# A change to a kernel

A Trainium2 kernel in raw Bass. Each change is traced through the code before it is run; then its result is given, and at the end why.

## The kernel

This version passes the check below. Parts that the changes do not touch are left out, as marked.

~~~python
from contextlib import ExitStack
import concourse.bass as bass
from concourse import mybir
P = 128
D = 64
TPC = 8
CE = P * TPC
U = 8
LEAD = 4
HOTS = 4
KEPT = 2
KRING = 6
EARLY = (2, 3)
GT = 10
XG = 42
NEG = -1.0e30
BIG = 1.0e30
TOP = 96
SB = 256
TG = 30
GE = P * TG
KF = 5
PC = 7
JP = TG // 2
# ... lines 25 to 30 stand in the diff
AX = mybir.AxisListType.X
class Step:
    def __init__(self, sem):
        self.sem, self.before = sem, 0
    def at(self, g):
        return self.before + g + 1
def gnn_kernel(nc, a, out):
    N, E = a["x"].shape[0], a["src"].shape[0]
    def loop(eng, start, end):
        return nc.Fori(start, end, engines=bass.OrderedEngineSet([eng.engine]), hint_back_edge=True)
    C = -(-E // CE)
    NG = -(-(N + P) // (2 * P * GT)) * 2
    NT = NG * GT
    NPAD = NT * P
    FULL, TAIL = N // P, N % P
    HALF = C // 2
    TWICE = C * CE - E
    assert C % 2 == 0 and C * KEPT % TPC == 0 and HALF <= P and TWICE % TPC == 0 and TAIL and E >= CE and (C - 1) * CE < E
    DUP = TWICE // TPC
    NGR = -(-E // GE)
    NSB = -(-N // SB)
    TWICE_G = NGR * GE - E
    assert NGR % 2 and NSB % 2 and NSB // 2 == 24 and E >= GE
    with ExitStack() as ctx:
        def sb(name, shape, dt=F32):
            return ctx.enter_context(nc.sbuf_tensor(name, shape, dt))
        def sem(name):
            return ctx.enter_context(nc.semaphore(name))
        def dram(name, shape, dt=F32):
            return nc.dram_tensor(name, shape, dt, kind="Internal").ap()
        msg_src = dram("msg_src", (NPAD, D))
# ... lines 62 to 67 stand in the diff
        iota_kept = dram("iota_kept", (1, JP * (NSB + P) * 2), BF16)
        rec_f = dram("rec_f", (NGR, P, TG))
        srow = dram("srow", (NGR, NSB * P), BF16)
        dcol = dram("dcol", (NGR, P, NSB))
        pair_rows = dram("pair_rows", (NSB, 2, NGR * P), BF16)
        bcol = dram("bcol", (P, NGR * NSB))
        soft = dram("soft", (NPAD, D + 2))
        QUADS = C * KEPT // TPC
        kept_rows = dram("kept_rows", (C, P, KEPT * D))
        soft_dst = dram("soft_dst", (NPAD, 1))
        X = sb("X", [P, NT, D])
        acc = sb("acc", [P, NPAD])
        keep = sb("keep", [P, NT * D])
# ... lines 81 to 86 stand in the diff
        lower = sb("lower", [P, P])
        trash = sb("trash", [P, 1])
        small = sb("small", [P, 32])
        gbase = sb("gbase", [P, NGR])
        gbase0 = sb("gbase0", [P, NGR])
        gbase_i = sb("gbase_i", [1, NGR], I32)
        gstate = sb("gstate", [P, 16])
        cmax = sb("cmax", [P, NSB])
# ... lines 95 to 104 left out
        iota_p1 = sb("iota_p1", [P, 2])
# ... lines 106 to 121 left out
        rdeg = sb("rdeg", [P, NT])
        ps = ctx.enter_context(nc.psum_tensor("ps", [P, 8, 512], F32))
        edge_cols = ExitStack()
        dstf = edge_cols.enter_context(nc.sbuf_tensor("dstf", [P, C, TPC], F32))
        srci = edge_cols.enter_context(nc.sbuf_tensor("srci", [P, C, TPC], I32))
        s_held = sem("held")
        def hold(eng):
            eng.sem_inc(s_held, 1)
        def bc(v, shape):
            return v.broadcast_to(shape)
        ld = sem("loads")
        loads, index_loads = [], []
        ld_index, ld_weights, ld_groups, records_saved = sem("index_loads"), sem("weight_loads"), sem("group_loads"), sem("records_saved")
        def col(v):
            return v.rearrange("(a b) -> a b", b=1)
        def row(v):
# ... lines 138 to 140 left out
        s_z = sem("zeroed")
        with nc.Block() as block:
# ... lines 143 to 180 left out
            s_i = sem("iotas")
            @block.gpsimd
            def _(pool):
                pool.memset(ident[:], 0.0).then_inc(s_i, 1)
# ... lines 185 to 197 left out
                pool.iota(iota_p1[:], [[P, 2]], base=1, channel_multiplier=1, allow_small_or_imprecise_dtypes=True).then_inc(s_i, 1)
# ... lines 199 to 206 left out
            def _(dve):
                dve.memset(X[:, FULL:NT, :], 0.0).then_inc(s_z, 1)
# ... lines 209 to 220 left out
                dve.tensor_copy(ident_b[:], ident[:]).then_inc(s_z, 1)
# ... lines 222 to 225 left out
        s_ones = sem("ones_row")
        out_sem = [[sem(f"rows_out{k}_{s}") for s in range(2)] for k in range(2)]
# ... lines 228 to 250 left out
        def phase(name, take, plan, rows, early=None, counting=None):
            with ExitStack() as scratch:
                used = []
                def pair(n, shape):
                    return [scratch.enter_context(nc.sbuf_tensor(f"{name}_{n}{k}", shape, F32)) for k in range(2)]
# ... lines 256 to 264 left out
                def done(ins, step):
                    if step not in steps:
                        steps[step] = Step(sem("node_" + step))
                    if step not in used:
                        used.append(step)
                    ins.then_inc(steps[step].sem, 1)
                def after(eng, step, g, back=0):
                    if step not in steps:
                        steps[step] = Step(sem("node_" + step))
                    if not (isinstance(g, int) and g < back):
                        eng.wait_ge(steps[step].sem, steps[step].at(g - back))
# ... lines 276 to 278 left out
                def store(k):
                    table, buf, cols, step, _ = rows[k]
                    def f(sp, g, s, turn):
                        after(sp, step, g)
                        hold(sp)
                        with nc.allow_non_contiguous_dma("a column of scores"):
                            sp.dma_start(node_rows(table, g), group_of(T, g)[:, :, 0:cols] if buf == "T" else src_of[buf][s][:, :, 0:cols]).then_inc(out_sem[k][s], 16)
# ... lines 286 to 308 left out
                    done(dve.tensor_tensor(tN[s][:], tN[s][:], group_of(keepN, g), ALU.add), "pre")
# ... lines 310 to 329 left out
                    done(dve.tensor_tensor(tN[s][:], tN[s][:], group_of(keepN, g), ALU.add), "pre")
# ... lines 331 to 530 left out
                if take in ("prop", "sage1", "sage2"):
                    @block.gpsimd
                    def _(pool):
                        for g in range(NG):
                            nodes = slice(g * (GT * P), (g + 1) * (GT * P))
                            if take != "prop":
                                after(pool, "sums", g)
                            done(pool.memset(acc[0:TOP, nodes], 0.0), "zeroed")
                            if take == "sage2":
                                done(pool.memset(acc[TOP:TOP + 1, nodes], NEG), "no_max")
# ... lines 541 to 545 left out
        s_acc0 = sem("acc_zeroed")
        gathered = [sem(f"gathered{k}") for k in range(U)]
        stored = [sem(f"kept_stored{k}") for k in range(KRING)]
        s_const, n_const = sem("constant_columns"), [0]
        s_next = sem("next_bases")
        n_next = [0]
        def zero_records():
            half = REC0 + 3300
            with nc.Block() as block:
                @block.vector
                def _(dve):
                    dve.memset(acc[:, REC0:half], 0.0).then_inc(s_acc0, 1)
                @block.gpsimd
                def _(pool):
                    pool.memset(acc[:, half:REC1], 0.0).then_inc(s_acc0, 1)
                    pool.memset(acc[:, DST0:DST1], 0.0).then_inc(s_acc0, 1)
        def move_bases(dve, to_start):
            if to_start:
                dve.tensor_copy(base_bc[:], base0[:]).then_inc(s_next, 1)
            else:
# ... lines 566 to 574 stand in the diff
                kept_in = [scope.enter_context(nc.semaphore(f"{name}_kept{h}")) for h in range(U if kept else 0)]
                FETCHED = TPC - kept
                def buf(n, shape, dt=F32, k=2):
                    return [scope.enter_context(nc.sbuf_tensor(f"{name}_{n}{i}", shape, dt)) for i in range(k)]
                B = {"G": buf("G", [P, TPC, cols], k=U), "idx": buf("idx", [P, TPC], I32, k=U),
                     "OH": buf("OH", [P, TPC, P], k=HOTS), "drel": buf("drel", [P, TPC])}
                if win_table is not None:
# ... lines 582 to 590 stand in the diff
                        if "msg" in B:
                            for m in B["msg"]:
                                dve.memset(m[:, :, D:D + 1], 1.0).then_inc(s_const, 1)
                            n_const[0] += len(B["msg"])
                            dve.wait_ge(s_const, n_const[0])
                        move_bases(dve, True)
                rounds = nc.values_load(rounds_i[0:1, 0:1], min_val=1, max_val=NT)
                with nc.Fori(0, rounds) as r:
                    def at(c, back=0):
                        return c + (1 + U - back)
                    def chunks(eng, *stages):
                        def iteration(i, k, hi):
                            for lag, body in stages:
                                s = k - lag
                                if s < hi and not (isinstance(i, int) and i * U + s < 0):
                                    body((i * U) + s, s % U, i + (s // U + 1), isinstance(i, int) and i * U + s == C - 1)
                        for k in range(U):
                            iteration(0, k, U)
                        with loop(eng, 1, C // U) as i:
                            for k in range(U):
                                iteration(i, k, U)
                        for k in range(C % U + max(lag for lag, _ in stages)):
                            iteration(C // U, k, C % U)
                    def wait_gather(eng, h, turn):
                        if kept:
                            eng.wait_ge(kept_in[h], turn * 16)
                        eng.wait_ge(gathered[h], turn * (16 * FETCHED))
                    def wait_loads(eng, h, turn):
                        eng.wait_ge(loaded[h % 2], turn * (U // 2 * load_inc) + (h // 2 + 1 - U // 2) * load_inc)
                    K = dict(S=S, B=B, at=at, rows_user=rows_user, oh_user=oh_user, wait_gather=wait_gather, wait_loads=wait_loads, chunks=chunks)
                    def run(eng, key):
                        chunks(eng, *[(lag, lambda c, h, turn, last, f=f: f(K, eng, c, h, turn)) for lag, f in programs[key]])
                    def gather(eng, c, h, turn):
                        eng.wait_ge(S[rows_user], at(c, U))
                        eng.wait_ge(S["idx"], at(c))
                        hold(eng)
                        for j in range(FETCHED):
                            if j % 2 == 0 and paces[j // 2]:
                                user, back = paces[j // 2]
                                if not (isinstance(c, int) and at(c, back) <= 0):
                                    eng.wait_ge(S[user], at(c, back))
                                    hold(eng)
                            gather_tile(eng, h, j)
                    def gather_tile(eng, h, j):
                        eng.indirect_dma_start(B["G"][h][:, j, :], None, src_table, bass.IndirectOffsetOnAxis(
                            ap=B["idx"][h][:, j:j + 1], axis=0)).then_inc(gathered[h], 16)
                    with nc.Block() as block:
                        if load_inc:
                            @block.sync
                            def _(sp):
                                def body(c, h, turn, last):
                                    b = h % 2
                                    if win_table is not None:
                                        first = sp.value_load(base_i[0:1, bass.ds(c, 1)], min_val=0, max_val=N)
                                        sp.wait_ge(S[win_user], at(c, 2))
                                        hold(sp)
                                        with nc.allow_non_contiguous_dma("a window's column"):
                                            sp.dma_start(B["win"][b][:], win_table[bass.ds(first, P), 0:wcols]).then_inc(loaded[b], 16)
                                    if edges:
                                        sp.wait_ge(S["edge_turned"], at(c, 2))
                                        hold(sp)
# ... lines 652 to 657 stand in the diff
                                    sp.dma_start(B["G"][h][:, FETCHED:TPC, :].rearrange("p j d -> p (j d)"), kept_rows[bass.ds(c, 1)].rearrange("o p n -> p (o n)")).then_inc(kept_in[h], 16)
                                chunks(sp, *([(0, load_kept)] if kept else []), (2, body))
                        @block.gpsimd
                        def _(eng):
                            chunks(eng, (0, lambda c, h, turn, last: gather(eng, c, h, turn)))
                        @block.vector
                        def _(dve):
                            for s in S.values():
                                dve.sem_inc(s, U)
                            run(dve, "dve")
                            dve.wait_ge(S[last_stage], at(C - 1))
# ... lines 669 to 675 left out
                    with nc.Block() as block:
                        @block.gpsimd
                        def _(eng):
                            landed = [(C // U + (k < C % U)) * (16 * FETCHED) for k in range(U)]
# ... lines 680 to 683 left out
                        def _(sp):
                            for s in [*S.values(), *loaded, *kept_in, s_held]:
# ... lines 686 to 688 left out
        def wide(v, m):
            return v.rearrange("p (j o) -> p j o", o=1).broadcast_to([P, TPC, m])
        iota_all = iota_f[:].rearrange("p (o n) -> p o n", o=1).broadcast_to([P, TPC, P])
        banks = lambda b: ps[:, b:b + 2, :].rearrange("p b q -> p (b q)").rearrange("p (j n) -> p j n", n=P)
        def one_hot(K, dve, c, h, turn):
            S, B, at, b = K["S"], K["B"], K["at"], h % 2
            dve.tensor_scalar(B["drel"][b][:], cols_of(dstf, c), base_bc[:, bass.ds(c, 1)], None, ALU.subtract).then_inc(S["drel"], 1)
            dve.wait_ge(S[K["oh_user"]], at(c, HOTS))
            dve.wait_ge(S["drel"], at(c))
            dve.tensor_tensor(B["OH"][h % HOTS][:], iota_all, wide(B["drel"][b][:], P), ALU.is_equal).then_inc(S["oh"], 1)
        def copy_indices(K, act, c, h, turn):
            S, B, at = K["S"], K["B"], K["at"]
            act.wait_ge(S[K["rows_user"]], at(c, U))
            hold(act)
            act.activation(B["idx"][h][:], cols_of(srci, c), ACT.Copy).then_inc(S["idx"], 1)
        def turn_one_hot(K, pe, c, h, turn):
            S, B, at, b = K["S"], K["B"], K["at"], h % 2
            pe.wait_ge(S["oh"], at(c))
            pe.wait_ge(S["oht"], at(c, 1))
# ... lines 708 to 718 stand in the diff
            for j in range(TPC):
                ins = pe.matmul(ps[0:m, 6 + h % 2, 0:P], rows(j), B["OH"][h % HOTS][:, j, :], start=(j == 0), stop=(j == TPC - 1))
            ins.then_inc(S["sums"], 1)
        def add_sums(K, dve, m, c, h):
            S, at = K["S"], K["at"]
            first = dve.value_load(base_i[0:1, bass.ds(c, 1)], min_val=0, max_val=N)
            dve.wait_ge(S["sums"], at(c))
            dve.wait_ge(S["acc"], at(c, 1))
            w = acc[0:m, bass.ds(first, P)]
            dve.tensor_tensor(w, w, ps[0:m, 6 + h % 2, 0:P], ALU.add).then_inc(S["acc"], 1)
# ... lines 729 to 736 stand in the diff
            dve.wait_ge(S["wp_rest"], at(c))
            dve.tensor_copy(mid, B["wrest"][b][:]).then_inc(S["wp_mid"], 1)
            dve.wait_ge(S["wp_mid"], at(c))
            dve.tensor_tensor(lo, B["wrest"][b][:], mid, ALU.subtract).then_inc(S["wp_lo"], 1)
        def msg_dve(K, dve, c, h, turn):
            S, B, at, b = K["S"], K["B"], K["at"], h % 2
            dve.wait_ge(S["pre"], at(c))
            dve.wait_ge(S["sums"], at(c, 2))
            K["wait_gather"](dve, h, turn)
            dve.tensor_tensor(B["msg"][b][:, :, 0:D], ps[:, 4 + b, :].rearrange("p (j d) -> p j d", d=D), B["G"][h][:], ALU.add).then_inc(S["summed"], 1)
# ... lines 747 to 755 stand in the diff
            act.wait_ge(S["summed"], at(c))
# ... lines 757 to 763 stand in the diff
            for q in range(TPC // 2):
                ins = pe.transpose(banks(2)[:, q, :], B["edge"][b][:, 2 * q:2 * q + 2, :].rearrange("p j d -> p (j d)"), ident[:])
            ins.then_inc(S["edge_turned"], 1)
        def msg_pe(K, pe, c, h, turn):
            S, B, at, b = K["S"], K["B"], K["at"], h % 2
            pe.wait_ge(S["edgeT"], at(c))
            pe.wait_ge(S["oht"], at(c))
            pe.wait_ge(S["wp_lo"], at(c))
            pe.wait_ge(S["summed"], at(c, 2))
            for q in range(TPC // 2):
                pe.matmul(ps[:, 4 + b, 2 * q * D:(2 * q + 2) * D], B["edgeT"][b][:, q, :], w_edge[:], start=True, stop=False)
                for j in (2 * q, 2 * q + 1):
                    for k in range(3):
                        ins = pe.matmul(ps[:, 4 + b, j * D:(j + 1) * D], B["OHT"][b][:, j, :], B["winp"][b][:, k * D:(k + 1) * D],
                                        start=False, stop=(k == 2 and j % 2 == 1))
            ins.then_inc(S["pre"], 1)
        def msg_pe_sum(K, pe, c, h, turn):
            S, B, at, b = K["S"], K["B"], K["at"], h % 2
            pe.wait_ge(S["msg"], at(c))
            sum_by_node(K, pe, lambda j: B["msg"][b][:, j, :], D + 1, c, h)
        def by_group(v, lo, n):
            return v[lo:lo + n * GE].rearrange("(g p j) -> p g j", p=P, j=TG)
        REC0, REC1, KEPT0 = C * TPC, C * TPC + NGR * KF * TG // 2, 4 * C * TPC + 3 * C + NT
        DST0 = KEPT0 + 2 * NGR * TG
        DST1 = DST0 + NGR * TG
        def in_acc(lo, dt=F32):
            return acc[:, lo:lo + NGR * TG].bitcast(dt).rearrange("p (g j) -> p g j", j=TG)
        g_src_i, g_dst_i, g_ew, g_ew2, g_dst = in_acc(REC0, I32), in_acc(REC0 + NGR * TG, I32), in_acc(KEPT0), in_acc(KEPT0 + NGR * TG), in_acc(DST0)
        recs = acc[:, REC0:REC1].bitcast(BF16).rearrange("p (g k j) -> p g k j", k=KF, j=TG)
        kept_G = [acc[:, lo:lo + TPC * D].rearrange("p (j d) -> p j d", d=D) for lo in (REC1, DST1, DST1 + TPC * D, KEPT0, KEPT0 + TPC * D, KEPT0 + 2 * TPC * D)]
        assert REC1 + TPC * D <= 4 * C * TPC and DST1 + 2 * TPC * D <= NPAD
        def store_kept(pool, q):
            pool.wait_ge(gathered[q % KRING], (q // KRING + 1) * (16 * TPC))
            per = TPC // KEPT
            pool.dma_start(kept_rows[q * per:(q + 1) * per].rearrange("c p n -> p c n"), kept_G[q % KRING].rearrange("p (c j) d -> p c (j d)", j=KEPT)).then_inc(stored[q % KRING], 16)
        def gather_kept(pool, lo, hi):
            for q in range(lo, hi):
                if q >= KRING:
                    pool.wait_ge(stored[q % KRING], (q // KRING) * 16)
                for t in range(TPC):
                    c, j = q * (TPC // KEPT) + t // KEPT, TPC - KEPT + t % KEPT
                    pool.indirect_dma_start(kept_G[q % KRING][:, t, :], None, msg_src, bass.IndirectOffsetOnAxis(
# ... lines 806 to 808 left out
        def group_setup():
            with ExitStack() as scope:
                def buf(n, shape, dt=F32):
                    return scope.enter_context(nc.sbuf_tensor("g_" + n, shape, dt))
# ... lines 813 to 816 left out
                made, cut, turned, plus, weighed = (scope.enter_context(nc.semaphore("g_" + n)) for n in ("made", "cut", "turned", "plus", "weighed"))
# ... lines 818 to 899 left out
        def need(eng, sem, value):
            if not (isinstance(value, int) and value <= 0):
                eng.wait_ge(sem, value)
        def clear_beside(pool):
            for lo, hi in ((0, REC0), (REC1 + TPC * D, KEPT0), (KEPT0 + 3 * TPC * D, DST0), (DST1 + 2 * TPC * D, NPAD)):
                pool.memset(acc[:, lo:hi], 0.0).then_inc(s_acc0, 1)
        def finish_kept(pool):
# ... lines 907 to 911 left out
            pool.memset(acc[:, REC1:REC1 + TPC * D], 0.0).then_inc(s_acc0, 1)
            pool.memset(acc[:, DST1:DST1 + 2 * TPC * D], 0.0).then_inc(s_acc0, 1)
            pool.memset(acc[:, KEPT0:KEPT0 + 3 * TPC * D], 0.0).then_inc(s_acc0, 1)
            pool.inc_swdge_sem(gathered[0:KRING], [n * (16 * TPC) for n in count], mode="sub")
        def build_slots(name, groups, depth, final):
            with ExitStack() as scope:
                S = {n: scope.enter_context(nc.semaphore(f"{name}_{n}")) for n in
                     "oh fields tot tots carry cnt most prod rank dlo off inside late slot ohslot routed base ids turned rows".split()}
                iota_in = scope.enter_context(nc.semaphore(f"{name}_iota_in"))
                loaded = [scope.enter_context(nc.semaphore(f"{name}_loaded{k}")) for k in range(depth)]
                left = [scope.enter_context(nc.semaphore(f"{name}_left{k}")) for k in range(depth)]
                def buf(n, shape, dt=F32, k=depth):
                    return [scope.enter_context(nc.sbuf_tensor(f"{name}_{n}{i}", shape, dt)) for i in range(k)]
# ... lines 925 to 929 left out
                oh, carry, totS = buf("oh", [P, JP, NSB, 2], BF16), buf("carry", [TG, JP, NSB, 2], BF16), buf("totS", [TG, NSB, 2], BF16)
# ... lines 931 to 938 left out
                def at(g, back=0):
                    return g + (1 + depth - back)
                def every(eng, *stages):
# ... lines 942 to 958 left out
                def sp_body(sp, g, b, turn):
                    sp.wait_ge(S["fields"], at(g, depth))
                    hold(sp)
                    sp.dma_start(recb[b][:].rearrange("p k j -> p (k j)"), rec_b[bass.ds(g, 1)].rearrange("o p n -> p (o n)")).then_inc(loaded[b], 16)
                    sp.dma_start(recf[b][:], rec_f[bass.ds(g, 1)].rearrange("o p n -> p (o n)")).then_inc(loaded[b], 16)
# ... lines 964 to 972 left out
                def dve_body(dve, g, b, turn):
# ... lines 974 to 978 left out
                    else:
                        field, target = lambda k: recb[b][:, k, :], recf[b][:]
                        dve.wait_ge(loaded[b], (turn + 1) * 32)
                    dve.tensor_tensor(oh[b][:], iota_s[:], over_s(field(0), NSB), ALU.is_equal).then_inc(S["oh"], 1)
# ... lines 983 to 985 left out
                    dve.wait_ge(S["oh"], at(g))
# ... lines 987 to 1008 left out
                    dve.tensor_tensor(ohslot[b][:], iota_slot[:], over_s(slot[b][:], P), ALU.is_equal).then_inc(S["ohslot"], 1)
# ... lines 1010 to 1012 left out
                def act_body(act, g, b, turn):
                    act.wait_ge(S["tot"], at(g))
                    act.wait_ge(S["carry"], at(g, depth))
                    act.activation(totS[b][:], ps[0:TG, 0, 0:NSB].rearrange("p (s o) -> p s o", o=1).broadcast_to([TG, NSB, 2]), ACT.Copy).then_inc(S["tots"], 1)
                def act_store(act, g, b, turn):
# ... lines 1018 to 1020 left out
                    act.activation(ids[b][:], ps[:, 4 + b, 0:2 * NSB], ACT.Copy).then_inc(S["ids"], 1)
                def act_rows(act, g, b, turn):
                    act.wait_ge(S["turned"], at(g))
                    act.wait_ge(left[b], turn * 80 + 80)
                    act.activation(rows[b][:], ps[0:2 * NSB, 6, 0:P // 2].bitcast(BF16), ACT.Copy).then_inc(S["rows"], 1)
                def pe_body(pe, g, b, turn):
                    pe.wait_ge(S["oh"], at(g))
# ... lines 1028 to 1051 left out
                with nc.Block() as block:
                    @block.sync
                    def _(sp):
# ... lines 1055 to 1060 left out
                        else:
                            with nc.allow_non_contiguous_dma("a row for every partition"):
                                sp.dma_start(flat(iota_s[:]), by_block.broadcast_to([P, JP * NSB * 2])).then_inc(iota_in, 16)
                                sp.dma_start(flat(iota_slot[:]), by_slot.broadcast_to([P, JP * P * 2])).then_inc(iota_in, 16)
# ... lines 1065 to 1178 left out
        def att_slots():
            with ExitStack() as scope:
                S = {n: scope.enter_context(nc.semaphore(f"att_{n}")) for n in
                     "block ohT flip0 flip1 ohs0 ohs1 gathered taken prod dot guard recip sim pos neg weight v hi rest mid lo summed red added".split()}
                rows_in = [scope.enter_context(nc.semaphore(f"att_rows_in{k}")) for k in range(4)]
                win_in = [scope.enter_context(nc.semaphore(f"att_win_in{k}")) for k in range(QS)]
                cols_in = scope.enter_context(nc.semaphore("att_cols_in"))
# ... lines 1186 to 1191 left out
                with nc.Fori(0, rounds) as r:
                    with ExitStack() as inner:
                        def buf(n, shape, dt=F32, k=2):
                            return [inner.enter_context(nc.sbuf_tensor(f"att_{n}{i}", shape, dt)) for i in range(k)]
# ... lines 1196 to 1207 left out
                        def sp_load(sp, i, s):
# ... lines 1209 to 1211 left out
                            sp.dma_start(rows[s % 4][:, :, 0:m * P], pair_rows[bass.ds(b, 1), :, q * PC * P:(q * PC + m) * P].broadcast_to([P, 2, m * P])).then_inc(rows_in[s % 4], 16)
# ... lines 1213 to 1216 left out
                        def act_block(act, b, k):
# ... lines 1218 to 1223 left out
                            act.activation(own[k][:, 1, :], base[:, :, one].rearrange("p g o -> p (g o)"), ACT.Copy, scale=coef[:, 11:12]).then_inc(S["block"], 1)
# ... lines 1225 to 1228 left out
                        def act_take(act, i, s):
# ... lines 1230 to 1232 left out
                            act.activation(C_[s % 4][:, 0:m, :], ps[:, 2 + s % 2, 0:m * W65].rearrange("p (c d) -> p c d", d=W65), ACT.Copy).then_inc(S["taken"], 1)
# ... lines 1234 to 1237 left out
                        def act_one_hots(act, i, s):
# ... lines 1239 to 1241 left out
                            act.activation(ohs[s % 4][:, 0:HALVES, :], turned(0, HALVES), ACT.Copy).then_inc(S["ohs0"], 1)
                            if m > HALVES:
                                act.wait_ge(S["flip1"], seconds(b, q) + 1)
                                act.activation(ohs[s % 4][:, HALVES:m, :], turned(1, m - HALVES), ACT.Copy).then_inc(S["ohs1"], 1)
                        def act_hi(act, i, s):
# ... lines 1247 to 1249 left out
                            act.activation(Vp[s % 4][:, 0:m, 0:D], V[s % 4][:, 0:m, :], ACT.Copy).then_inc(S["hi"], 1)
                        def act_mid(act, i, s):
                            b, q, n, m = place(i, s)
                            act.wait_ge(S["rest"], n + 1)
                            act.activation(Vp[s % 4][:, 0:m, D:2 * D], V[s % 4][:, 0:m, :], ACT.Copy).then_inc(S["mid"], 1)
# ... lines 1255 to 1310 left out
                        def dve_add(dve, i, s):
# ... lines 1312 to 1314 left out
                            dve.wait_ge(S["summed"], n + 1)
# ... lines 1316 to 1351 left out
                        def pe_sum(pe, i, s):
# ... lines 1353 to 1362 left out
                            ins.then_inc(S["summed"], 1)
# ... lines 1364 to 1388 left out
        def slot_sums(name):
            with ExitStack() as scope:
                S = {n: scope.enter_context(nc.semaphore(f"{name}_{n}")) for n in "ohT ohd gathered taken summed red turned added coff coh csum cadd".split()}
                chunk_in = gathered[0:2]
                rows_in = [scope.enter_context(nc.semaphore(f"{name}_rows_in{k}")) for k in range(RING)]
                cols_in = [scope.enter_context(nc.semaphore(f"{name}_cols_in{k}")) for k in range(2)]
# ... lines 1395 to 1405 left out
                with nc.Fori(0, rounds) as r:
                    with ExitStack() as inner:
                        def buf(n, shape, dt=F32, k=2):
                            return [inner.enter_context(nc.sbuf_tensor(f"{name}_{n}{i}", shape, dt)) for i in range(k)]
# ... lines 1410 to 1417 left out
                        def sp_load(sp, i, s):
# ... lines 1419 to 1423 left out
                            if q % BATCH == 0:
# ... lines 1425 to 1427 left out
                                sp.dma_start(rows[ring][:, 0:w], srow[bass.ds(g, 1), 2 * q * P:2 * q * P + w].broadcast_to([P, w])).then_inc(rows_in[ring], 16)
# ... lines 1429 to 1443 left out
                        def dve_reduce(dve, i, s):
# ... lines 1445 to 1448 left out
                            dve.wait_ge(S["summed"], n + 1)
# ... lines 1450 to 1467 left out
                        def dve_chunk(dve, i, s):
# ... lines 1469 to 1472 left out
                            dve.tensor_scalar(chunk_off[k][:], chunk_dst[:, bass.ds(n, 1), :].rearrange("p o j -> p (o j)"), base_bc[:, bass.ds(n + (C - XG), 1)], None, ALU.subtract).then_inc(S["coff"], 1)
# ... lines 1474 to 1476 left out
                            dve.tensor_tensor(chunk_oh[k][:], chunk_iota[:], pairs, ALU.is_equal).then_inc(S["coh"], 1)
# ... lines 1478 to 1501 left out
                        def act_take(act, i, s):
# ... lines 1503 to 1505 left out
                            act.activation(G[s % RING][:, 0:m, :], ps[:, s % RING, 0:m * 3 * D].rearrange("p (c n) -> p c n", c=m), ACT.Copy).then_inc(S["taken"], 1)
# ... lines 1507 to 1518 left out
                        def pe_sum(pe, i, s):
# ... lines 1520 to 1528 left out
                            ins.then_inc(S["summed"], 1)
# ... lines 1530 to 1571 left out
        def soft_act_prep(K, act, c, h, turn):
            S, B, at, b = K["S"], K["B"], K["at"], h % 2
            act.wait_ge(S["oh_turned"], at(c))
# ... lines 1575 to 1577 left out
            act.activation(B["OHT"][b][:], banks(0), ACT.Copy).then_inc(S["oht"], 1)
        def soft_act_ratio(K, act, c, h, turn):
            S, B, at, b = K["S"], K["B"], K["at"], h % 2
            act.wait_ge(S["em"], at(c))
            act.activation(B["Q"][b][:, 0:TOP], B["q"][b][:, 7:8].broadcast_to([P, TOP]), ACT.Exp).then_inc(S["ratio"], 1)
# ... lines 1583 to 1586 left out
        def soft_pe_spread(K, pe, c, h, turn):
            S, B, at, b = K["S"], K["B"], K["at"], h % 2
            pe.wait_ge(S["em"], at(c))
            pe.wait_ge(S["oht"], at(c))
# ... lines 1591 to 1603 left out
        def soft_pe_rows(K, pe, c, h, turn):
# ... lines 1605 to 1607 left out
            pe.matmul(ps[0:TOP + 1, 5, b * P:(b + 1) * P], B["Q"][b][:], ident[:], start=True, stop=True).then_inc(S["rows"], 1)
        def soft_pe_sum(K, pe, c, h, turn):
            pe.wait_ge(K["S"]["msg"], K["at"](c))
            sum_by_node(K, pe, lambda j: K["B"]["msg"][h % 2][:, j, :], D + 1, c, h)
        def soft_dve_old(K, dve, c, h, turn):
# ... lines 1613 to 1617 left out
            dve.tensor_copy(B["mrow"][b][:], acc[TOP:TOP + 1, bass.ds(first, P)]).then_inc(S["mrow"], 1)
        def soft_dve_top(K, dve, c, h, turn):
# ... lines 1620 to 1622 left out
            dve.wait_ge(S["oht"], at(c))
# ... lines 1624 to 1654 left out
        def soft_dve_msg(K, dve, c, h, turn):
            S, B, at, b = K["S"], K["B"], K["at"], h % 2
            dve.wait_ge(S["ex"], at(c))
            dve.wait_ge(S["sums"], at(c, 2))
            dve.tensor_tensor(B["msg"][b][:], B["G"][h][:, :, 0:D + 1], wide(B["e"][b][:, 4], D + 1), ALU.mult).then_inc(S["msg"], 1)
        def soft_dve_add(K, dve, c, h, turn):
            S, B, at, b = K["S"], K["B"], K["at"], h % 2
            first = dve.value_load(base_i[0:1, bass.ds(c, 1)], min_val=0, max_val=N)
            w = acc[0:D + 1, bass.ds(first, P)]
            dve.wait_ge(S["rows"], at(c))
            dve.wait_ge(S["acc"], at(c, 1))
            dve.tensor_tensor(w, w, ps[0:D + 1, 5, b * P:(b + 1) * P], ALU.mult).then_inc(S["scaled"], 1)
            dve.wait_ge(S["sums"], at(c))
            dve.wait_ge(S["scaled"], at(c))
            dve.tensor_tensor(w, w, ps[0:D + 1, 6 + b, 0:P], ALU.add).then_inc(S["acc"], 1)
        def soft_dve_row(K, dve, c, h, turn):
# ... lines 1671 to 1673 left out
            hold(dve)
            dve.tensor_copy(acc[TOP:TOP + 1, bass.ds(first, P)], ps[TOP:TOP + 1, 5, b * P:(b + 1) * P]).then_inc(S["top_row"], 1)
# ... lines 1676 to 1679 left out
        counts = ExitStack()
        count_s = counts.enter_context(nc.sbuf_tensor("count_s", [P, JP, NSB, 2], BF16))
        count_slot = counts.enter_context(nc.sbuf_tensor("count_slot", [P, JP, P, 2], BF16))
        s_counted = sem("counted")
        def count_tiles(pool):
            pool.iota(count_s[:], [[0, JP], [1, NSB], [0, 2]], base=0, channel_multiplier=0, allow_small_or_imprecise_dtypes=True).then_inc(s_counted, 1)
            pool.iota(count_slot[:], [[0, JP], [1, P], [0, 2]], base=1, channel_multiplier=0, allow_small_or_imprecise_dtypes=True).then_inc(s_counted, 1)
            pool.wait_ge(s_counted, 2)
        phase("enter", None, {"v": [(0, "xc"), (0, "var"), (1, "own"), (0, "h"), (1, "dst_row")],
                              "a": [(0, "square"), (0, "std"), (1, "src_row"), (0, "hT")],
# ... lines 1690 to 1695 stand in the diff
        s_kept = sem("dst_kept")
        c_v, c_a, c_p = sem("setup_dve"), sem("setup_act"), sem("setup_pe")
        with nc.Block() as block:
            @block.gpsimd
            def _(pool):
                pool.wait_ge(ld_index, 16 * len(index_loads))
                gather_kept(pool, 0, EARLY[0])
            @block.sync
            def _(sp):
                for t, v in ((g_src_i, a["src"]), (g_dst_i, a["dst"]), (g_ew, a["edge_weight"]), (g_ew2, a["edge_weight_n2"])):
                    sp.dma_start(t[:, 0:NGR - 1, :], by_group(v, 0, NGR - 1)).then_inc(ld_groups, 16)
                    sp.dma_start(t[:, NGR - 1:NGR, :], by_group(v, E - GE, 1)).then_inc(ld_groups, 16)
                sp.wait_ge(c_v, 12)
                sp.dma_start(dst_kept[:], dstf[:].rearrange("p c j -> p (c j)")).then_inc(s_kept, 16)
# ... lines 1710 to 1715 stand in the diff
                dve.tensor_copy(dstf[:], dsti).then_inc(c_v, 1)
                dve.wait_ge(c_v, 1)
                dve.tensor_reduce(lo_hi[:, 0, :], dstf[:], AX, ALU.min).then_inc(c_v, 1)
                dve.tensor_reduce(lo_hi[:, 1, :], dstf[:], AX, ALU.max).then_inc(c_v, 1)
                dve.tensor_copy(coef[:, 6:7], coef[:, 5:6]).then_inc(c_v, 1)
                dve.wait_ge(c_v, 4)
                dve.scalar_tensor_tensor(coef[:, 7:8], coef[:, 6:7], -1.0, coef[:, 6:7], ALU.mult, ALU.min).then_inc(c_v, 1)
                dve.tensor_reduce(coef[:, 8:9], coef[:, 2:5], AX, ALU.max).then_inc(c_v, 1)
# ... lines 1724 to 1733 left out
                dve.memset(dstf[0:DUP, C - 1, :], -4.0 * P).then_inc(c_v, 1)
# ... lines 1735 to 1742 left out
                for k in range(4):
                    dst = (base_bc[:], hi_bc)[k // 2]
# ... lines 1745 to 1747 left out
                dve.tensor_tensor(hi_bc, hi_bc, base_bc[:], ALU.subtract).then_inc(c_v, 1)
                dve.tensor_copy(base0[:], base_bc[:])
                dve.tensor_copy(base_i[:], base_bc[0:1, :]).then_inc(c_v, 1)
                dve.wait_ge(c_v, 26)
                dve.tensor_reduce(small[:, 6:7], hi_bc, AX, ALU.max).then_inc(c_v, 1)
                dve.tensor_scalar(lim, iota_f[:, 0:NT], float(P), None, ALU.mult).then_inc(c_v, 1)
# ... lines 1754 to 1757 left out
                dve.wait_ge(c_v, 30)
                dve.tensor_copy(rounds_i[:], small[0:1, 7:8]).then_inc(c_v, 1)
                dve.wait_ge(c_v, 31)
            @block.scalar
            def _(act):
                act.wait_ge(c_v, 7)
                act.activation(coef[:, 10:13], coef[:, 2:5], ACT.Exp).then_inc(c_a, 1)
# ... lines 1765 to 1770 stand in the diff
                for k in range(4):
                    pe.transpose(ps[0:HALF, k, 0:P], lo_hi[:, k // 2, (k % 2) * HALF:(k % 2 + 1) * HALF], ident[:])
                pe.transpose(ps[0:D, 4, 0:D + 1], w_msg2[:], ident[0:D + 1, 0:D + 1])
                pe.transpose(ps[0:D, 5, 0:D], w_lin[:, 0:D], ident[0:D, 0:D])
                pe.transpose(ps[0:D, 6, 0:D], w_lin[:, D:2 * D], ident[0:D, 0:D]).then_inc(c_p, 1)
                pe.wait_ge(c_v, 19)
                for k in range(4):
# ... lines 1778 to 1794 stand in the diff
        phase("after_msg", "msg", {"v": [(4, "rest"), (2, "xc"), (1, "z"), (2, "var"), (2, "h"), (3, "wh"), (1, "x_msg"), (3, "norm2"), (4, "lo")],
                                   "a": [(2, "square"), (2, "std"), (0, "sums"), (2, "hT"), (1, "zT"), (4, "mid"), (3, "wh_square"), (3, "norm"), (3, "hi")],
                                   "p": [(1, "mean"), (2, "turned"), (1, "z_turned"), (3, "own"), (1, "upd")]},
              [(att, "T", 3 * (D + 1), "pieces", 4)])
        att_slots()
        chunks_kept = ExitStack()
        chunk_src = chunks_kept.enter_context(nc.sbuf_tensor("chunk_src", [P, XG, TPC], I32))
        chunk_dst = chunks_kept.enter_context(nc.sbuf_tensor("chunk_dst", [P, XG, TPC], F32))
        chunk_iota = chunks_kept.enter_context(nc.sbuf_tensor("chunk_iota", [P, TPC // 2, P, 2], BF16))
        first_edge = XG * GE - (C - XG) * CE
        whole, part = first_edge // CE, first_edge % CE // TPC
        assert XG % 2 == 0 and 0 <= first_edge and whole < XG and part % 32 == 0
        s_chunks, s_masked = sem("chunk_columns"), sem("chunks_masked")
        with nc.Block() as block:
            @block.sync
            def _(sp):
                sp.dma_start(chunk_src[:].rearrange("p c j -> p (c j)"), src_kept[:, (C - XG) * TPC:]).then_inc(s_chunks, 16)
                sp.dma_start(chunk_dst[:].rearrange("p c j -> p (c j)"), dst_kept[:, (C - XG) * TPC:]).then_inc(s_chunks, 16)
                sp.wait_ge(s_chunks, 32)
            @block.vector
            def _(dve):
                dve.tensor_copy(chunk_iota[:], iota_f[:].rearrange("p (o n t) -> p o n t", o=1, t=1).broadcast_to([P, TPC // 2, P, 2])).then_inc(s_masked, 1)
# ... lines 1817 to 1826 left out
        phase("after_sage1", "sage1", {"v": [(1, "mean"), (2, "rest"), (2, "own"), (2, "lo")], "a": [(0, "sums"), (1, "hi"), (2, "mid"), (1, "hT")],
# ... lines 1828 to 1830 left out
        chunks_kept.close()
        tables.close()
        dstf = edge_cols.enter_context(nc.sbuf_tensor("dstf_again", [P, C, TPC], F32))
        srci = edge_cols.enter_context(nc.sbuf_tensor("srci_again", [P, C, TPC], I32))
        again = sem("edge_columns_again")
        with nc.Block() as block:
            @block.sync
            def _(sp):
                sp.dma_start(dstf[:].rearrange("p c j -> p (c j)"), dst_kept[:]).then_inc(again, 16)
# ... lines 1840 to 1845 left out
        edge_pass("soft", "drel oh idx oh_turned oht mrow old top new u l em ratio spread rows e1 e2 e3 e4 ex msg scaled top_row sums acc",
# ... lines 1847 to 1853 left out
                  rows_user="msg", win_user="em", win_table=soft_dst, wcols=1, paces=(None, ("spread", U - 2), ("oh_turned", U - 4), ("sums", U - 1)))
        edge_cols.close()
        phase("leave", "soft", {"v": [(1, "soft")], "a": [(0, "sums")], "p": [(1, "mean")]}, [])
        s_out = sem("out")
# ... lines 1858 to 1878 left out
~~~

## The check

Each version is built for the chip and then run in the instruction-level simulator with its race detector on. The run must end, and the outputs must be finite and agree with the reference within bounds. A version can fail by a data race, a semaphore race, a deadlock, NaN or inf, wrong values, a read of memory that it has not written, or a refusal by the build. The simulator fills memory that was never written with NaN and refuses most reads of bytes that still belong to an earlier tile. The race detector takes semaphore waits and drains, with what follows from them, as order. Queue order serves between TensorE's matmuls and transposes, except in the row-tile case below; on another engine it does not order a compute instruction's write after an earlier compute instruction's read, whatever the distance. It also counts as data races, when nothing orders them, two engines on one PSUM bank and 32-partition quadrant, reads included; two matmuls from different row tiles of one tiling mode into one bank and quadrant; and two Pool instructions in which different Q7 cores both read or both write the same 16 partitions, the cores being counted from each operand's start partition. A wait on an engine's compute instruction covers its earlier compute instructions. Most reads of SBUF or PSUM bytes last written under another tensor's name are refused, padding included.

## Change 1, to the kernel above

~~~diff
--- before.py
+++ after.py
@@ -25,6 +25,7 @@
 ROUND = 12582912.0
 F32 = mybir.dt.float32
 I32 = mybir.dt.int32
+I16 = mybir.dt.int16
 BF16 = mybir.dt.bfloat16
 ALU = mybir.AluOpType
 ACT = mybir.ActivationFunctionType
@@ -62,6 +63,8 @@
         msg_dst = dram("msg_dst", (NPAD, D))
         att = dram("att", (NPAD, 3 * (D + 1)), BF16)
         dst_kept = dram("dst_kept", (P, C * TPC))
+        DT = -(-C * TPC // P)
+        dst_rows = dram("dst_rows", (DT * P // TPC, CE), I16)
         src_kept = dram("src_kept", (P, C * TPC), I32)
         sage_rows = dram("sage_rows", (NPAD, 3 * D), BF16)
         rec_b = dram("rec_b", (NGR, P, KF * TG), BF16)
@@ -81,6 +84,7 @@
         base_bc = sb("base_bc", [P, C])
         base0 = sb("base0", [P, C])
         base_i = sb("base_i", [1, C], I32)
+        node_of = sb("node_of", [P, C])
         rounds_i = sb("rounds_i", [1, 1], I32)
         ident = sb("ident", [P, P])
         iota_f = sb("iota_f", [P, P])
@@ -566,9 +570,10 @@
                 dve.tensor_scalar(base_bc[:], base_bc[:], float(P), float(N), ALU.add, ALU.min).then_inc(s_next, 1)
             dve.drain()
             dve.tensor_copy(base_i[:], base_bc[0:1, :]).then_inc(s_next, 1)
+            dve.tensor_scalar(node_of[:], base_bc[:], iota_p1[:, 0:1], -1.0, ALU.add, ALU.add).then_inc(s_next, 1)
             dve.drain()
         def edge_pass(name, stages, src_table, cols, bufs, programs, rows_user, oh_user="sums", win_user="pre",
-                      last_stage="acc", win_table=None, wcols=0, edges=False, oht=F32, kept=0, paces=()):
+                      last_stage="acc", win_table=None, wcols=0, edges=False, by_row=False, oht=F32, kept=0, paces=()):
             with ExitStack() as scope:
                 S = {n: scope.enter_context(nc.semaphore(f"{name}_{n}")) for n in stages.split()}
                 loaded = [scope.enter_context(nc.semaphore(f"{name}_loaded{k}")) for k in range(2)]
@@ -582,9 +587,11 @@
                     B["win"], B["OHT"] = buf("win", [P, wcols]), buf("OHT", [P, TPC, P], oht)
                 if edges:
                     B["edge"] = buf("edge", [P, TPC, D])
+                if by_row:
+                    B["row"] = buf("row", [P, CE], I16)
                 for n, shape, dt, k in bufs:
                     B[n] = buf(n, shape, dt, k)
-                load_inc = 16 * ((win_table is not None) + edges)
+                load_inc = 16 * ((win_table is not None) + edges + by_row)
                 with nc.Block() as block:
                     @block.vector
                     def _(dve):
@@ -652,6 +659,11 @@
                                         lo = E - CE if last else c * CE
                                         rows = a["edge_attr_64"][bass.ds(lo, CE), :].rearrange("(p j) d -> p j d", j=TPC)
                                         sp.dma_start(B["edge"][b][:], rows).then_inc(loaded[b], 16)
+                                    if by_row:
+                                        sp.wait_ge(S["oht"], at(c, 2))
+                                        hold(sp)
+                                        with nc.allow_non_contiguous_dma("a row for every partition"):
+                                            sp.dma_start(B["row"][b][:], dst_rows[bass.ds(c, 1), :].broadcast_to([P, CE])).then_inc(loaded[b], 16)
                                 def load_kept(c, h, turn, last):
                                     sp.wait_ge(S[rows_user], at(c, U))
                                     hold(sp)
@@ -708,11 +720,11 @@
             for j in range(TPC):
                 ins = pe.transpose(banks(0)[:, j, :], B["OH"][h % HOTS][:, j, :], ident[:])
             ins.then_inc(S["oh_turned"], 1)
-        def take_one_hot(K, act, c, h, turn, user):
-            S, B, at, b = K["S"], K["B"], K["at"], h % 2
-            act.wait_ge(S["oh_turned"], at(c))
-            act.wait_ge(S[user], at(c, 2))
-            act.activation(B["OHT"][b][:], banks(0), ACT.Copy).then_inc(S["oht"], 1)
+        def row_one_hot(K, dve, c, h, turn, user):
+            S, B, at, b = K["S"], K["B"], K["at"], h % 2
+            K["wait_loads"](dve, h, turn)
+            dve.wait_ge(S[user], at(c, 2))
+            dve.tensor_scalar(B["OHT"][b][:].rearrange("p j n -> p (j n)"), B["row"][b][:], node_of[:, bass.ds(c, 1)], None, ALU.is_equal).then_inc(S["oht"], 1)
         def sum_by_node(K, pe, rows, m, c, h):
             S, B, at = K["S"], K["B"], K["at"]
             pe.wait_ge(S["acc"], at(c, 2))
@@ -729,8 +741,7 @@
         def msg_dve_split(K, dve, c, h, turn):
             S, B, at, b = K["S"], K["B"], K["at"], h % 2
             hi, mid, lo = (B["winp"][b][:, k * D:(k + 1) * D] for k in range(3))
-            K["wait_loads"](dve, h, turn)
-            dve.wait_ge(S["pre"], at(c, 2))
+            row_one_hot(K, dve, c, h, turn, "pre")
             dve.tensor_copy(hi, B["win"][b][:]).then_inc(S["wp_hi"], 1)
             dve.wait_ge(S["wp_hi"], at(c))
             dve.tensor_tensor(B["wrest"][b][:], B["win"][b][:], hi, ALU.subtract).then_inc(S["wp_rest"], 1)
@@ -747,9 +758,9 @@
         def msg_dve_add(K, dve, c, h, turn):
             add_sums(K, dve, D + 1, c, h)
         def msg_act_prep(K, act, c, h, turn):
-            take_one_hot(K, act, c, h, turn, "pre")
             S, B, at, b = K["S"], K["B"], K["at"], h % 2
             act.wait_ge(S["edge_turned"], at(c))
+            act.wait_ge(S["pre"], at(c, 2))
             act.activation(B["edgeT"][b][:], banks(2)[:, 0:TPC // 2, :], ACT.Copy).then_inc(S["edgeT"], 1)
         def msg_act(K, act, c, h, turn):
             S, B, at, b = K["S"], K["B"], K["at"], h % 2
@@ -757,7 +768,6 @@
             act.activation(B["msg"][b][:, :, 0:D], B["msg"][b][:, :, 0:D], ACT.Relu).then_inc(S["msg"], 1)
         def msg_pe_prep(K, pe, c, h, turn):
             S, B, at, b = K["S"], K["B"], K["at"], h % 2
-            turn_one_hot(K, pe, c, h, turn)
             K["wait_loads"](pe, h, turn)
             pe.wait_ge(S["edgeT"], at(c, 1))
             hold(pe)
@@ -1690,6 +1700,9 @@
                               "p": [(1, "own"), (1, "src"), (0, "turned"), (1, "dst")]},
               [(msg_src, "rowsrc", D, "src_row", 1), (msg_dst, "tN", D, "dst_row", 1)], early=load_indices, counting=count_tiles)
         work = acc[:, 4 * C * TPC:]
+        turned_rows = ExitStack()
+        rows_made = turned_rows.enter_context(nc.sbuf_tensor("rows_made", [P, DT, P], I16))
+        s_row_turn, s_row_cast, s_rows = sem("dst_rows_turned"), sem("dst_rows_cast"), sem("dst_rows_stored")
         lo_hi = work[:, 0:2 * C].rearrange("p (k c) -> p k c", k=2)
         hi_bc = work[:, 2 * C:3 * C]
         lim = work[:, 3 * C:3 * C + NT]
@@ -1710,6 +1723,9 @@
                 sp.wait_ge(ld_index, 16 * len(index_loads))
                 sp.dma_start(src_kept[:], srci[:].rearrange("p c j -> p (c j)")).then_inc(s_kept, 16)
                 sp.wait_ge(s_kept, 32)
+                sp.wait_ge(s_row_cast, 4)
+                sp.dma_start(dst_rows.rearrange("r (j n) -> (r j) n", n=P).rearrange("(k q) n -> q k n", q=P), rows_made[:]).then_inc(s_rows, 16)
+                sp.wait_ge(s_rows, 16)
             @block.vector
             def _(dve):
                 dve.wait_ge(ld_index, 16 * len(index_loads))
@@ -1765,6 +1781,10 @@
                 act.activation(coef[:, 7:8], coef[:, 7:8], ACT.Exp).then_inc(c_a, 1)
                 act.wait_ge(c_a, 2)
                 act.activation(coef[:, 7:8], coef[:, 7:8], ACT.Ln, bias=small[:, 1:2]).then_inc(c_a, 1)
+                for k in range(4):
+                    n = min(4, DT - 4 * k)
+                    act.wait_ge(s_row_turn, k + 1)
+                    act.activation(rows_made[:, 4 * k:4 * k + n, :], ps[:, k, 0:n * P].rearrange("p (k n) -> p k n", n=P), ACT.Copy).then_inc(s_row_cast, 1)
             @block.tensor
             def _(pe):
                 pe.wait_ge(c_v, 3)
@@ -1778,17 +1798,24 @@
                     pe.matmul(ps[:, k, 0:HALF], bc(small[0:HALF, 2 + k:3 + k], [HALF, P]), ident[0:HALF, 0:HALF],
                               start=True, stop=True)
                 pe.matmul(ps[0:D + 1, 7, 0:D], w_msg2T[:], w_upd1[:], start=True, stop=True).then_inc(c_p, 1)
+                pe.wait_ge(c_v, 24)
+                for k in range(DT):
+                    n = min(P, C * TPC - k * P)
+                    ins = pe.transpose(ps[0:n, k // 4, k % 4 * P:(k % 4 + 1) * P], dstf[:].rearrange("p c j -> p (c j)")[:, k * P:k * P + n], ident[:])
+                    if k % 4 == 3 or k == DT - 1:
+                        ins.then_inc(s_row_turn, 1)
+        turned_rows.close()
         group_setup()
         build_slots("slots", NGR, 2, True)
         counts.close()
         zero_records()
-        edge_pass("msg", "drel oh idx oh_turned oht edge_turned edgeT wp_hi wp_rest wp_mid wp_lo pre summed msg sums acc", msg_src, D,
+        edge_pass("msg", "drel oh idx oht edge_turned edgeT wp_hi wp_rest wp_mid wp_lo pre summed msg sums acc", msg_src, D,
                   [("edgeT", [2 * D, TPC // 2, P], F32, 2), ("msg", [P, TPC, D + 1], F32, 2),
                    ("winp", [P, 3 * D], BF16, 2), ("wrest", [P, D], F32, 2)],
                   {"dve": [(LEAD, one_hot), (LEAD + 1, msg_dve_split), (LEAD + 2, msg_dve), (LEAD + 3, msg_dve_add)], "act": [(0, copy_indices), (LEAD + 1, msg_act_prep), (LEAD + 2, msg_act)],
                    "pe": [(LEAD + 1, msg_pe_prep), (LEAD + 2, msg_pe), (LEAD + 3, msg_pe_sum)]},
-                  rows_user="summed", win_user="wp_rest", win_table=msg_dst, wcols=D, edges=True, oht=BF16, kept=KEPT,
-                  paces=(("sums", U), ("oh_turned", U - 3), ("pre", U - 2)))
+                  rows_user="summed", win_user="wp_rest", win_table=msg_dst, wcols=D, edges=True, by_row=True, oht=BF16, kept=KEPT,
+                  paces=(("sums", U), ("edge_turned", U - 3), ("pre", U - 2)))
         edge_cols.close()
         tables = ExitStack()
         T = tables.enter_context(nc.sbuf_tensor("T", [P, NT, 3 * (D + 1)], BF16))
~~~

### Trace

1. The diff, hunk by hunk.
- Adds `I16`.
- Adds `DT` and a DRAM table `dst_rows` of `(DT * P // TPC, CE)` int16.
- Adds SBUF `node_of` [P, C] fp32.
- `move_bases` also writes `node_of`, with one more `s_next` increment.
- `edge_pass` gains `by_row`, `B["row"]` (two [P, CE] int16) and a third load on `loaded[b]`.
- `take_one_hot` gives way to `row_one_hot` on Vector; `msg_dve_split` calls it.
- `msg_act_prep` keeps a `pre` wait; `msg_pe_prep` drops `turn_one_hot`.
- `rows_made` [P, DT, P] int16 and three semaphores are added; the setup block gains transposes (banks 0 to 3), casts and a store.
- The msg pass drops stage `oh_turned`; the second pace becomes `edge_turned`.

2. Sizes. N and E are not printed. `NSB // 2 == 24` with odd `NSB` gives 49 blocks, so N is at most 12544 and fits int16, as does -512. Four rounds of casts want DT from 13 to 16. E = 200000 meets every printed assertion and serves as the worked case: C = 196, HALF = 98, DUP = 88, DT = ceil(1568/128) = 13. The table has 208 rows; the pass reads 0 to 195.

3. Is `node_of` the right node? `iota_p1` has base 1 and channel multiplier 1, so column 0 is p + 1. Then `base_bc + (p + 1) - 1` is base + p. `base_bc` is written before the first `dve.drain()` and `node_of` before the second, so the later scalar read is ordered. The next write follows `dve.wait_ge(S[last_stage], at(C - 1))`, and chunk C-1's acc follows its sums, pre and oht. No printed line waits on `s_next`, so its extra increment meets nothing visible.

4. Does the layout give the transpose? Transposed row k*128+q holds column c*8+j of `dstf`, at n the edge in partition n. The store sends `rows_made[q, k, n]` to row k*128+q of the view `(r j) n`, so `dst_rows[c, j*128+n]` is the destination of edge (n, j). `row_one_hot` compares it at partition m with base+m, giving `OHT[m, j, n]`, exactly the transpose of `OH[n, j, m]`. Duplicates hold -512 and match no node, since bases are not negative. Values below 2^24 compare exactly in fp32, and 1.0 is exact in BF16.

5. When do the setup transposes write banks 0 to 3? `pe.wait_ge(c_v, 24)` must cover Vector's reads of the base broadcasts, whose lines are left out. Counting back from `dve.wait_ge(c_v, 26)`: the copy into `base_i` is 26, the `hi_bc` subtract 25, so the four copies of `for k in range(4)` come at or before 24. Counting forward, the reduce and `lim` are 27 and 28, two more reach 30 and `rounds_i` 31, which agrees. The `dstf` memset precedes that loop, so the transposes see masked columns.

6. First to last transposes: k = 0..3 fill bank 0 and raise `s_row_turn` to 1; k = 7 and 11 raise 2 and 3; k = 12 has n = 32, writes `ps[0:32, 3, 0:128]` and raises 4. Scalar reads bank k only after k+1, while PE has moved to another bank. The store waits `s_row_cast` 4 and then `s_rows` 16. No wait leads back from these to Vector, so no cycle appears.

7. What does the fourth cast read beyond partition 31? It reads `ps[:, 3, 0:128]`, all partitions. The earlier matmul wrote columns 0 to 97 of every partition, and the `lo_hi` transpose wrote partitions 0 to 97 of all 128 columns. The corner at partitions and columns 98 to 127 depends on the "enter" phase's use of bank 3, whose lines are left out. The result lands in table rows never read. This stays an open risk, without a printed line that shows a fault.

8. `rows_made`: the casts cover indices 0-3, 4-7, 8-11 and 12, so every byte is written under that name before the store. `turned_rows.close()` comes after the block that waits for the store.

9. Loads. `load_inc` is 48. For chunk 0, h = 0 and turn = 1: 1*(4*48) + (0+1-4)*48 = 48. Chunk 2 wants 96; chunk 8, turn 2, wants 240, the fifth load of slot 0. Could chunk c's increments complete c-2's count early? The window DMA waits `wp_rest` of c-2, which comes after Vector waited for all 48 of it, so no. The row buffer's rewrite waits `S["oht"]` at c-2, its sole reader.

10. Removed waits. `turn_one_hot` held PE's only direct `S["oh"]` wait, yet `sum_by_node` still reads `OH`. Is that read now unordered? `msg_pe_sum` waits `msg`; Scalar's `msg_act` waits `act.wait_ge(S["summed"], at(c))`; Vector issued oh(c) two iterations before summed(c). A wait on a compute instruction covers its engine's earlier compute instructions, so oh(c) is ordered through the chain. The overwrite of OH waits `sums` at c-4, and that is now its sole reader.

11. Other overwrites: OHT[b] and winp[b] wait `pre` at c-2 inside `row_one_hot`, the last matmul that read both. edgeT[b] keeps its own `pre` wait in `msg_act_prep`. PE reads OHT after `pe.wait_ge(S["oht"], at(c))`. Banks 0 and 1 are idle in this pass; bank 2 keeps its `edgeT` wait.

12. Deadlock? In iteration k Vector's split(k-5) needs pre(k-7), PE's work of iteration k-1, which needs oht(k-7), edgeT(k-7) and summed(k-9), all earlier. Vector's msg(k-6) needs pre(k-6); before it PE runs prep(k-5), needing edgeT(k-6) and loads(k-5). Those loads wait oht(k-7) at most. Pool's gather c waits edge_turned(c-5), whose chain reaches back to summed(c-10). The start increments of U free the first trips: for chunk 0 `at(0, 2)` is 7, below 8. No cycle is found.

13. Legality and space. int16 SBUF input with an fp32 [P, 1] scalar and BF16 output suits Vector; the Trainium skill's Vector page says a pointer scalar converts at its own dtype. The row DMA is a plain contiguous 2 KiB broadcast with no cast, legal on the SP queue. New space is 4096 bytes in the msg pass, 3328 in setup and 784 throughout; the visible msg-pass tensors come to about 172 KiB, and the whole total cannot be formed. `soft` still finds `turn_one_hot`, and its own prep copies OHT.

14. Weighing. No certain fault emerges. The riskiest new access is the row-built one-hot, closed by `dve.wait_ge(S[user], at(c, 2))` and PE's `oht` wait. What remains is the stale bank 3 corner, the inferred count 24 and unseen space. The forecast is a pass.

Verdict before the run: it passes the check (chance of passing: 77 in 100).

### Result

The version passed the check.

## Why change 1 passed

A near version failed with a data race:

~~~text
RaceCondition: Single-core race (core 0)
WRITE(acc) without proper synchronization with prior op WRITE(acc) that updates group_loads to 80, but this WRITE only waited on group_loads >= 0. The prior op is SDMA packets on HWDGE queue of SP (qSPDynamicHW) engines 0,1,2,3,4,5,6,7,8,9,10,11,12,13,14,15 (#30 on engine 0).
Prior Instruction I-1039 :  SP DMACopy out=[dt.float32@acc_set+6960:[[12800, 128], [30, 52], [1, 30]]] in=[dt.float32@edge_weight_set:[[30, 128], [3840, 52], [1, 30]]] queue=qSPDynamicHW mode=Copy oob_is_err=True cce_op=AluOpType.bypass single_packet=False ant_dge_precooked=True  update:S[group_loads]+=16
[cut]
~~~

From that version to this one:

~~~diff
--- before.py
+++ after.py
@@ -1701,5 +1701,6 @@
               [(msg_src, "rowsrc", D, "src_row", 1), (msg_dst, "tN", D, "dst_row", 1)], early=load_indices, counting=count_tiles)
         work = acc[:, 4 * C * TPC:]
-        rows_made = work[:, 3 * C + NT:3 * C + NT + DT * P // 2].bitcast(I16).rearrange("p (k n) -> p k n", n=P)
+        turned_rows = ExitStack()
+        rows_made = turned_rows.enter_context(nc.sbuf_tensor("rows_made", [P, DT, P], I16))
         s_row_turn, s_row_cast, s_rows = sem("dst_rows_turned"), sem("dst_rows_cast"), sem("dst_rows_stored")
         lo_hi = work[:, 0:2 * C].rearrange("p (k c) -> p k c", k=2)
@@ -1724,5 +1725,5 @@
                 sp.wait_ge(s_kept, 32)
                 sp.wait_ge(s_row_cast, 4)
-                sp.dma_start(dst_rows.rearrange("r (j n) -> (r j) n", n=P).rearrange("(k q) n -> q k n", q=P), rows_made).then_inc(s_rows, 16)
+                sp.dma_start(dst_rows.rearrange("r (j n) -> (r j) n", n=P).rearrange("(k q) n -> q k n", q=P), rows_made[:]).then_inc(s_rows, 16)
                 sp.wait_ge(s_rows, 16)
             @block.vector
@@ -1804,4 +1805,5 @@
                     if k % 4 == 3 or k == DT - 1:
                         ins.then_inc(s_row_turn, 1)
+        turned_rows.close()
         group_setup()
         build_slots("slots", NGR, 2, True)
~~~

During setup, Sync fills `g_src_i`, `g_dst_i`, `g_ew` and `g_ew2`, views of `acc`, in the same block where Scalar makes the int16 casts. The casts never wait on `ld_groups`, so the place chosen for `rows_made` decides.

The near version put it at `work[:, 3 * C + NT:...]`. Since `work` starts at `4 * C * TPC`, that is `4 * C * TPC + 3 * C + NT`, exactly `KEPT0`, where `g_ew = in_acc(KEPT0)` begins. With C = 196 and NT = 100 it is 6272 + 588 + 100 = 6960, the message's `acc_set+6960`. The prior write is the `edge_weight` load, fifth in the Sync loop, hence `group_loads` 80. The other write is cut; it is likely the first cast, which waits only on `s_row_turn`, matching `group_loads >= 0`.

Here `rows_made` is its own `nc.sbuf_tensor`, sharing no byte with `acc`. `lim` ends at `KEPT0`, so the older scratch stays clear. The tensor closes after the block in which Sync waits `s_rows` 16.

The deciding rule comes from the message: a write to the bytes of an earlier Sync DMA's write needs a wait. The Trainium skill's DMA page likewise takes a DMA as landed only at its full semaphore count. On a chip a late load could overwrite cast rows, or a cast the weights; not run.

The trace in hindsight. The forecast was right. Step 8 carries it for storage: `rows_made` is written under its own name and closed after the store. It did not ask what else occupies `acc` from `KEPT0` during the casts, and step 14 named the one-hot as riskiest instead, so the danger shown by the near version went unnamed. One clause is false: step 12 says the loads of k-5 wait oht(k-7) at most, but the window load waits `wp_rest` of k-7, which Vector issues after oht(k-7). That is still Vector's work of iteration k-2, so the finding of no cycle stands. Steps 5 and 7 rested on left-out lines: the count 24 by counting back, and the bank 3 corner. Step 13 left the space total open. The pass settles the space for this build, and in the simulator that neither the corner nor the count causes a failure.

To carry over. When scratch is carved from a large shared tensor, compute its start offset and compare it with every other view live in that block, including DMA destinations whose semaphore the new writer never waits on.
